# A change to a kernel

A Trainium2 kernel in raw Bass. Each change is traced through the code before it is run; then its result is given, and at the end why.

## The inputs

The reference program's inputs, by name, type and shape:

~~~text
x: float32 [2, 512, 128]
ctx_768: float32 [2, 154, 96]
mask_BxS_bf1: bool [2, 512]
mask_BxS2_bf1: bool [2, 154]
mask_BxS2_bk0: bool [2, 154]
L0_attn_lower_bound: float32 [128]
L0_attn_W_in: float32 [128, 384]
L0_attn_W_out: float32 [128, 128]
L0_xattn_Wq: float32 [128, 128]
L0_xattn_Wk: float32 [96, 128]
L0_xattn_Wv: float32 [96, 128]
L0_xattn_W_film_in: float32 [128, 256]
L0_xattn_b_film_in: float32 [256]
L0_xattn_W_film_out: float32 [128, 256]
L0_xattn_b_film_out: float32 [256]
L0_xattn_g_norm_in: float32 [128]
L0_xattn_b_norm_in: float32 [128]
L0_xattn_g_norm_out: float32 [128]
L0_xattn_b_norm_out: float32 [128]
L0_xattn_g_ffn: float32 [128]
L0_xattn_b_ffn: float32 [128]
L0_xattn_W1: float32 [128, 512]
L0_xattn_b1: float32 [512]
L0_xattn_W2: float32 [512, 128]
L0_xattn_b2: float32 [128]
L0_xattn_log_dt: float32 [128]
L0_xattn_A_re: float32 [128, 64]
L0_xattn_A_im: float32 [128, 64]
L0_xattn_C_re: float32 [128, 64]
L0_xattn_C_im: float32 [128, 64]
L0_xattn_D_skip: float32 [128]
L0_xattn_mod_gate: float32 []
L0_ffn_in_proj_w: float32 [384, 128]
L0_ffn_in_proj_b: float32 [384]
L0_ffn_out_proj_w: float32 [128, 128]
L0_ffn_out_proj_b: float32 [128]
L0_ffn_ln1_g: float32 [128]
L0_ffn_ln1_b: float32 [128]
L0_ffn_ln2_g: float32 [128]
L0_ffn_ln2_b: float32 [128]
L0_ffn_wg: float32 [128, 8]
L0_ffn_w1: float32 [8, 128, 512]
L0_ffn_b1: float32 [8, 512]
L0_ffn_w2: float32 [8, 512, 128]
L0_ffn_b2: float32 [8, 128]
L1_attn_w_q: float32 [16, 128, 64]
L1_attn_w_k: float32 [16, 128, 64]
L1_attn_w_v: float32 [16, 128, 64]
L1_attn_w_o: float32 [1024, 128]
L1_xattn_ln_x_g: float32 [96]
L1_xattn_ln_x_b: float32 [96]
L1_xattn_ln_l_g: float32 [128]
L1_xattn_ln_l_b: float32 [128]
L1_xattn_qn_g: float32 [64]
L1_xattn_kn_g: float32 [64]
L1_xattn_Wq: float32 [128, 128]
L1_xattn_Wkv: float32 [256, 96]
L1_xattn_Wlkv: float32 [256, 128]
L1_xattn_Wo: float32 [128, 128]
L1_xattn_bo: float32 [128]
L1_ffn_gate_w: float32 [8, 128]
L1_ffn_w1: float32 [8, 128, 704]
L1_ffn_w2: float32 [8, 704, 128]
L1_ffn_w3: float32 [8, 128, 704]
~~~

## The kernel

This version passes the check below. Parts that the changes do not touch are left out, as marked.

~~~python
from contextlib import ExitStack
import concourse.bass as bass
import numpy as np
from concourse import mybir
F32 = mybir.dt.float32
BF16 = mybir.dt.bfloat16
U8 = mybir.dt.uint8
ALU = mybir.AluOpType
ACT = mybir.ActivationFunctionType
AX_X = mybir.AxisListType.X
P = 128
B, S, D = 2, 512, 128
T = B * S
NT = T // P
S2, DC = 154, 96
REST = S2 - P
EPS = 1e-5
NEG = -1.0e30
# ... lines 19 to 21 left out
H_X, DH_X, TOP = 4, 32, 32
N_ST, LOW, HIGH = 64, 32, 16
FF0, E0, CAP = 512, 8, 128
H_L, DK = 16, 64
PAIRS = H_L // 2
H_C = 2
KEYS = S2 + S
# ... lines 29 to 40 left out
PACK_LAT = [("expert_rank", 8), ("l_WkvT", 256), ("l_WqT", 128), ("l_WlkvT", 256), ("l_WoT", 128), ("ctx", 4 * DC), ("lx_g", 1),
# ... lines 42 to 44 left out
LINES = [("ffn_b2", 128), ("m_ob", 128), ("l_bo", 128), ("b_film", 512)]
def width(pack):
    return sum(n for _, n in pack)
def views(pack, ap):
    out, at = {}, 0
# ... lines 50 to 58 left out
def _build(nc, dram, ctx):
    semaphores = {}
    def sem(name):
        if name not in semaphores:
            semaphores[name] = ctx.enter_context(nc.semaphore(name))
        return semaphores[name]
    SB = ctx.enter_context(nc.sbuf_tensor("SB", [P, 53200], F32))
    PS = ctx.enter_context(nc.psum_tensor("PS", [P, 4096], F32))
    def bank(i, n=1):
        return PS[:, 512 * i:512 * (i + n)]
    class Space:
        def __init__(self, at, end):
            self.at, self.end = at, end
        def __call__(self, n, dtype=F32):
            a = SB[:, self.at:self.at + n]
            self.at += n
            assert self.at <= self.end, (self.at, self.end)
# ... lines 76 to 79 left out
    mix = views(PACK_MIX, keep(width(PACK_MIX)))
    lat = views(PACK_LAT, keep(width(PACK_LAT)))
    rows = {name: keep(128) for name in ROWS}
    lines = views(LINES, keep(sum(n for _, n in LINES)))
    mod_gate, text_mask = keep(1), keep(NT)
# ... lines 85 to 91 stand in the diff
    W = Space(stream.at, stream.at + 8792)
    ssm, dft, ffn = (views(pk, W(width(pk))) for pk in (PACK_SSM, PACK_DFT, PACK_FFN))
    exp_w = views(PACK_EXP, Space(stream.at, stream.at + 8792)(width(PACK_EXP)))
    W2 = Space(W.end, W.end + width(PACK_ATT))
    att = views(PACK_ATT, W2(width(PACK_ATT)))
    free_at = W2.end
    END = 53200
    ident = mix["ident"]
# ... lines 100 to 102 left out
        def follow(ins):
            count[0] += 1
            ins.then_inc(done, 1)
            engine.wait_ge(done, count[0])
        return follow
    norms = [0, 0]
    def norm(dve, follow, src, out, n=NT, first_half=None, prepare=None):
# ... lines 110 to 136 left out
    def turn_pe(pe, src, b0, wait, first_half=None):
        turns[0] += 1
        for t in range(NT):
# ... lines 140 to 143 left out
            ins = pe.transpose(PS[:, 512 * b0 + 128 * t:512 * b0 + 128 * t + 128], src[:, t, :], ident)
        ins.then_inc(sem("turned"), 1)
    def stay_warm(pe, n, b, moving=None):
        moving = mix["x"][:, 0:512] if moving is None else moving
        for _ in range(n):
            pe.matmul(bank(b)[:, 0:moving.shape[1]], ones, moving, start=True, stop=True)
    A = Space(END - 7 * T - 1, END)
    gate_v, gate_q, forget, keys, qk, carried, mixed = (A(T) for _ in range(7))
    one_less = A(1)
    def a_sp(sp):
        a0 = W.end - 8792
        n_table = 4 * N_ST + 1 + LOW + HIGH + 6
        sp.dma_start(SB[:, a0:a0 + n_table], dram["ssm"][:, 0:n_table]).then_inc(sem("table_in"), 16)
        sp.dma_start(SB[:, 0:T + 384 + 129], dram["mix"][:, 0:T + 384 + 129]).then_inc(sem("mix_in"), 16)
        sp.dma_start(SB[:, T + 513:width(PACK_MIX)], dram["mix"][:, T + 513:]).then_inc(sem("mix_in2"), 16)
        sp.dma_start(SB[:, a0 + n_table:a0 + width(PACK_SSM)], dram["ssm"][:, n_table:]).then_inc(sem("ssm_in"), 16)
        r0 = width(PACK_MIX) + width(PACK_LAT)
        sp.dma_start(SB[:, r0:r0 + 1024], dram["rows"].to_broadcast([P, 8 * D])).then_inc(sem("small_in"), 16)
        sp.dma_start(SB[0:1, r0 + 1024:r0 + 1024 + 896], dram["lines"]).then_inc(sem("small_in"), 16)
# ... lines 163 to 169 stand in the diff
        sp.dma_start(SB[:, a1:a1 + width(PACK_DFT)], dram["dft"]).then_inc(sem("dft_in"), 16)
        a2 = a1 + width(PACK_DFT)
        sp.dma_start(SB[:, a2:a2 + width(PACK_FFN)], dram["ffn"]).then_inc(sem("ffn_in"), 16)
# ... lines 173 to 179 stand in the diff
        pe.wait_ge(sem("mix_in"), 16)
        for m in range(3):
            for n in range(2):
                pe.matmul(bank(2 * m + n), mix["W_in"][:, 128 * m:128 * m + 128], mix["xT"][:, 512 * n:512 * n + 512],
                          start=True, stop=True).then_inc(sem("a_features"), 1)
        pe.wait_ge(sem("s_stack"), 1)
        for i in range(4):
            ins = pe.transpose(bank(7)[:, 128 * i:128 * i + 128], stack[:, 128 * i:128 * i + 128], ident)
        ins.then_inc(sem("s_stack_turned"), 1)
        pe.wait_ge(sem("mix_in2"), 16)
        stay_warm(pe, 2, 6)
# ... lines 191 to 196 left out
        stay_warm(pe, 2, 4)
# ... lines 198 to 203 left out
    def a_act(act):
# ... lines 205 to 210 left out
        act.activation(forget, bank(4, 2), ACT.Sigmoid, scale=-1.0).then_inc(sem("a_gates"), 1)
    def a_dve(dve, follow):
        dve.memset(ones, 1.0).then_inc(sem("ones_set"), 1)
# ... lines 214 to 226 left out
        dve.tensor_tensor(mixed[:, 512:], qk[:, 0:512], carried[:, 0:512], ALU.subtract).then_inc(sem("a_mixed"), 1)
# ... lines 228 to 233 left out
        norm(dve, follow, tiled(xsum), tiled(xs), first_half="stage_half", prepare=add).then_inc(sem("stage_done"), 1)
# ... lines 235 to 263 left out
    Bf.at = Late.at
# ... lines 265 to 269 left out
    def b_dve_stack(dve, follow):
# ... lines 271 to 280 left out
        dve.scalar_tensor_tensor(d_tab[:, 4 * N_ST:6 * N_ST], d_tab[:, 4 * N_ST:6 * N_ST], MAGIC,
                                 d_tab[:, 2 * N_ST:4 * N_ST], ALU.subtract, ALU.subtract).then_inc(sem("s_turns"), 1)
# ... lines 283 to 314 left out
    def b_dve_tables(dve, follow):
# ... lines 316 to 322 left out
        dve.scalar_tensor_tensor(low_k, low_k, MAGIC, low_r, ALU.subtract, ALU.subtract).then_inc(sem("s_angles"), 1)
# ... lines 324 to 342 left out
    def b_dve_skip(dve, follow):
        dve.wait_ge(sem("s_taps_copied"), 16)
        dve.wait_ge(sem("small_in"), SMALL)
# ... lines 346 to 359 left out
    def b_act_stack(act):
        act.wait_ge(sem("table_in"), 16)
        act.activation(d_dt, ssm["log_dt"], ACT.Exp).then_inc(sem("s_dt"), 1)
        act.wait_ge(sem("s_dta"), 1)
        act.activation(dt_(8), dt_(0), ACT.Exp).then_inc(sem("s_trig"), 1)
        act.wait_ge(sem("s_turns"), 1)
        act.activation(d_tab[:, 6 * N_ST:8 * N_ST], d_tab[:, 4 * N_ST:6 * N_ST], ACT.Sin, scale=-TWO_PI).then_inc(sem("s_trig"), 1)
# ... lines 367 to 373 left out
    def b_pool_sines(pool):
        pool.wait_ge(sem("s_tables"), 4)
        sines = lag(high_k[:, 2048:], HIGH)
        pool.tensor_tensor(sines, sines, v_T[:, :, None].to_broadcast([P, 128, HIGH]), ALU.mult).then_inc(sem("s_angles"), 1)
        pool.wait_ge(sem("s_angles"), 3)
    def b_act_tables(act):
        act.wait_ge(sem("s_rates"), 1)
        act.activation(low_e, low_e, ACT.Exp).then_inc(sem("s_tables"), 1)
        act.wait_ge(sem("s_angles"), 1)
        act.activation(low_k, low_k, ACT.Sin, scale=-TWO_PI, bias=ssm["quarter_angle"]).then_inc(sem("s_tables"), 1)
        act.wait_ge(sem("s_angles"), 2)
        act.activation(high_k[:, 0:2048], high_k[:, 0:2048], ACT.Sin, scale=-TWO_PI, bias=0.25 * TWO_PI).then_inc(sem("s_tables"), 1)
        act.activation(high_k[:, 2048:], high_k[:, 2048:], ACT.Sin, scale=-TWO_PI).then_inc(sem("s_tables"), 1)
        act.wait_ge(sem("s_rates"), 2)
        act.activation(high_e, high_e, ACT.Exp).then_inc(sem("s_tables"), 1)
# ... lines 389 to 396 left out
    def b_pe_pre(pe):
# ... lines 398 to 407 left out
        for b in range(B):
            pe.matmul(bank(b), V_T[:, S2 * b:S2 * b + 128], film_w, start=True, stop=True).then_inc(sem("x_vf"), 1)
        for b in range(B):
            pe.matmul(bank(6 + b)[0:REST, :], V_T[:, S2 * b + 128:S2 * b + S2], film_w, start=True, stop=True).then_inc(sem("x_vf"), 1)
        pe.wait_ge(sem("x_small_in"), 8)
        turn_pe(pe, tiled(xs), 4, (sem("stage_done"), 1), (sem("stage_half"), 1))
    def b_act_pre(act):
        act.wait_ge(sem("x_kv"), 1)
        act.activation(K_T, bank(0)[:, 0:308], ACT.Copy, scale=float(1.0 / np.sqrt(DH_X))).then_inc(sem("x_kv_in"), 1)
        act.wait_ge(sem("x_kv"), 2)
        act.activation(V_T, bank(1)[:, 0:308], ACT.Copy).then_inc(sem("x_kv_in"), 1)
        for h in range(H_X):
            act.wait_ge(sem("x_scorer"), h + 1)
            act.activation(score_w.rearrange("p (b h g) -> p b h g", b=B, h=H_X)[:, :, h, :],
                           bank(2 + h)[:, 0:308].rearrange("p (b g) -> p b g", b=B), ACT.Copy).then_inc(sem("x_small_in"), 1)
        for b in range(B):
            act.wait_ge(sem("x_vf"), b + 1)
            act.activation(vf0[:, 512 * b:512 * b + 512], bank(b), ACT.Copy).then_inc(sem("x_small_in"), 1)
        act.wait_ge(sem("x_rest_clear"), 1)
        for b in range(B):
            act.wait_ge(sem("x_vf"), b + 3)
            act.activation(vf1[0:REST, 512 * b:512 * b + 512], bank(6 + b)[0:REST, :], ACT.Copy).then_inc(sem("x_small_in"), 1)
        act.wait_ge(sem("turned"), 1)
        act.activation(xsT, bank(4, 2), ACT.Copy).then_inc(sem("turned_in"), 1)
    def b_pool_pre(pool, follow):
        pool.wait_ge(sem("small_in"), SMALL)
# ... lines 434 to 468 left out
    def b_pe_attention(pe):
        pe.wait_ge(sem("turned_in"), 1)
        pe.wait_ge(sem("masks_in"), 1)
        pe.wait_ge(sem("ones_set"), 2)
        def score(t):
            if t >= 2:
                pe.wait_ge(sem("x_scores_in"), t - 1)
            b = t // (NT // B)
            for g in range(2):
                o = bank(2 * (t % 2) + g)[:, 0:2 * S2]
                pe.matmul(o, xsT[:, 128 * t:128 * t + 128], score_w[:, 4 * S2 * b + 2 * S2 * g:4 * S2 * b + 2 * S2 * g + 2 * S2],
                          start=True, stop=False)
                pe.matmul(o, ones_low, mask_low[:, 2 * S2 * b:2 * S2 * b + 2 * S2], start=False, stop=True)\
                  .then_inc(sem("x_scores"), 1)
# ... lines 483 to 589 left out
    def b_act_attention(act):
# ... lines 591 to 598 left out
        def exponentials(i):
# ... lines 600 to 602 left out
            bias = minus_max[:, i:i + 1]
            act.activation(all_exp[i % 4], scores(i), ACT.Exp, bias=bias).then_inc(sem("x_exp"), 1)
            act.wait_ge(sem("x_selected"), i + 1)
            act.activation(rest_exp[i % 4], left[i % 4], ACT.Exp, bias=bias).then_inc(sem("x_exp"), 1)
            at = slice(TOP * i, TOP * i + TOP)
            act.activation(best_exp[:, at], best[:, at], ACT.Exp, bias=bias, accum_out=total[:, i:i + 1]).then_inc(sem("x_exp"), 1)
        def diagonals(t):
# ... lines 610 to 612 left out
            for h in range(H_X):
                i = H_X * t + h
                act.activation(diag[h], ident, ACT.Copy, scale=share[:, i:i + 1]).then_inc(sem("x_diag"), 1)
        def film_in(t):
            act.wait_ge(sem("x_film"), t + 1)
            act.activation(film[:, 512 * t:512 * t + 512], bank(6 + t % 2), ACT.Copy).then_inc(sem("x_film_in"), 1)
# ... lines 619 to 643 left out
    def attn_in(act, t):
# ... lines 645 to 647 left out
        act.activation(attn0[:, 128 * t:128 * t + 128], bank(4 + t % 2)[:, 0:128], ACT.Copy).then_inc(sem("x_attn_in"), 1)
        act.activation(attn1[0:REST, 128 * t:128 * t + 128], bank(4 + t % 2)[0:REST, 128:256], ACT.Copy).then_inc(sem("x_attn_in"), 1)
    def b_pool_attention(pool, follow):
        for i in range(STEPS):
# ... lines 652 to 660 left out
            pool.tensor_tensor(probs[i % 8], all_exp[i % 4], rest_exp[i % 4], ALU.subtract).then_inc(sem("x_probs"), 1)
# ... lines 662 to 677 left out
    def b_pe_ssm(pe):
# ... lines 679 to 692 left out
        pe.wait_ge(sem("turned_in"), 2)
# ... lines 694 to 702 left out
        for t in range(NT):
            pe.matmul(PS[:, 3072 + 128 * t:3072 + 128 * t + 128], ones[0:1, :], lines["ffn_b2"][0:1, :], start=True, stop=False)
            for k in range(4):
                ins = pe.matmul(PS[:, 3072 + 128 * t:3072 + 128 * t + 128], gelu[:, T * k + 128 * t:T * k + 128 * t + 128],
# ... lines 707 to 709 left out
    def b_act_ssm(act):
        act.wait_ge(sem("turned"), 2)
        act.wait_ge(sem("ffn_in"), 16)
        act.wait_ge(sem("f_inner_kept"), 1)
        act.activation(hT, bank(4, 2), ACT.Identity, scale=ffn["ffn_g"], bias=ffn["ffn_b"]).then_inc(sem("turned_in"), 1)
        for k in range(4):
            act.wait_ge(sem("f_hidden"), k + 1)
            act.activation(gelu[:, T * k:T * k + T], bank(2 * (k % 2), 2), ACT.Gelu, bias=ffn["ffn_b1"][:, k:k + 1])\
# ... lines 718 to 724 stand in the diff
        dve.wait_ge(sem("u_affine"), 1)
        late = slice(NT // 2, NT)
        follow(dve.tensor_tensor(tiled(u)[:, late], tiled(u_n)[:, late], fv[:, late, 0], ALU.mult))
        dve.tensor_tensor(tiled(u)[:, late], tiled(u)[:, late], fv[:, late, 1], ALU.add).then_inc(sem("s_u_late"), 1)
        two = lambda a, j: a[:, None, 128 * j:128 * j + 128].to_broadcast([P, 2, 128])
        bd = lambda a: a.rearrange("p (b d) -> p b d", b=2)
        for j in range(4):
            dve.wait_ge(sem("s_spectra"), j + 1)
            re, im = bd(bank(j)[:, 0:256]), bd(bank(4 + j)[:, 0:256])
            at = slice(256 * j, 256 * j + 256)
            dve.tensor_tensor(bd(Y_re[:, at]), re, two(taps_re, j), ALU.mult)
            dve.tensor_tensor(bd(prod_a[:, at]), im, two(taps_im2, j), ALU.mult)
            dve.tensor_tensor(bd(Y_im[:, at]), im, two(taps_re2, j), ALU.mult)
            follow(dve.tensor_tensor(bd(prod_b[:, at]), re, two(taps_im2, j), ALU.mult))
            dve.tensor_tensor(Y_re[:, at], Y_re[:, at], prod_a[:, at], ALU.subtract)
            dve.tensor_tensor(Y_im[:, at], Y_im[:, at], prod_b[:, at], ALU.add).then_inc(sem("s_product"), 1)
        dve.memset(dft["dft_sin"].rearrange("p (c l) -> p c l", c=4)[:, 1:4, 0:1], 0.0).then_inc(sem("s_product"), 1)
        dve.wait_ge(sem("s_conv"), 4)
        y = PS[:, 0:2048].rearrange("p (c b d) -> p c b d", c=4, b=4)
# ... lines 744 to 750 left out
        norm(dve, follow, tiled(inner), tiled(inner_n), first_half="f_half").then_inc(sem("f_normed"), 1)
# ... lines 752 to 758 left out
        follow(norm(dve, follow, tiled(xsum), tiled(xn), prepare=add))
        follow(dve.tensor_tensor(tiled(xn), tiled(xn), every(rows["g_out"]), ALU.mult))
        follow(dve.tensor_tensor(xsum, xn, u_n, ALU.add))
        norm(dve, follow, tiled(xsum), tiled(xs), first_half="stage_half").then_inc(sem("stage_done"), 1)
# ... lines 763 to 778 left out
    def c_sp(sp):
        sp.wait_ge(sem("s_product"), 5)
        sp.wait_ge(sem("f_normed"), 1)
        sp.dma_start(SB[:, mha_at:mha_at + width(PACK_MHA)], dram["mha"]).then_inc(sem("mha_in"), 16)
        sp.dma_start(SB[:, selection_at:selection_at + 8192], dram["moe"]).then_inc(sem("moe_in"), 16)
    def c_pe(pe):
# ... lines 785 to 802 left out
        pe.wait_ge(sem("turned_in"), 3)
# ... lines 804 to 829 left out
        pe.wait_ge(sem("turned_in"), 4)
# ... lines 831 to 836 left out
        pe.matmul(bank(6)[:, 0:NT * E0], ones, by_tile, start=False, stop=True).then_inc(sem("g_counted"), 1)
# ... lines 838 to 857 left out
    def c_act(act):
        act.wait_ge(sem("c_merged"), 1)
        act.activation(merged, bank(2, 2), ACT.Copy).then_inc(sem("c_merged_in"), 1)
        act.wait_ge(sem("turned"), 3)
        act.activation(xsT, bank(0, 2), ACT.Copy).then_inc(sem("turned_in"), 1)
        act.wait_ge(sem("c_qkv"), 2)
        act.activation(d_k, bank(4), ACT.Copy).then_inc(sem("c_v_in"), 1)
        act.wait_ge(sem("c_qkv"), 3)
        act.activation(d_v, bank(5), ACT.Copy).then_inc(sem("c_v_in"), 1)
        act.wait_ge(sem("c_qkv"), 4)
        act.activation(v_1, bank(6), ACT.Identity, bias=mha["b_v"]).then_inc(sem("c_v_in"), 1)
        act.wait_ge(sem("c_scores"), 1)
        act.activation(attended, bank(0, 2), ACT.Sigmoid, scale=float(1.0 / np.sqrt(DH_X))).then_inc(sem("c_v_in"), 1)
        act.wait_ge(sem("turned"), 4)
        act.activation(y1T, bank(0, 2), ACT.Identity, scale=mha["ln1_g"], bias=mha["ln1_b"]).then_inc(sem("turned_in"), 1)
        act.wait_ge(sem("g_hot"), 1)
        act.activation(g_cand, g_logit, ACT.Exp).then_inc(sem("g_exp"), 1)
        act.wait_ge(sem("g_coef_turned"), 1)
        act.activation(coef_T[0:E0, :], PS[0:E0, 0:1024], ACT.Copy).then_inc(sem("g_coef_in"), 1)
    def c_dve(dve, follow):
        every = lambda a: a[:, None, :].to_broadcast([P, NT, 128])
        dve.wait_ge(sem("turned_in"), 3)
        dve.wait_ge(sem("c_merged"), 2)
        dve.tensor_tensor(merged_bias[0:E0, :], bank(4)[0:E0, 0:128], mha["m_b2"][0:E0, :], ALU.add).then_inc(sem("c_merged_in"), 1)
        dve.tensor_tensor(d_x, xsT[:, 0:512], xsT[:, 512:], ALU.subtract).then_inc(sem("c_dx"), 1)
# ... lines 883 to 888 left out
        two = lambda a: a[:, None, :].to_broadcast([P, 2, 512])
# ... lines 890 to 892 left out
        def add(k):
            c = slice(512 * k, 512 * k + 512)
            dve.wait_ge(sem("c_out"), k + 1)
            follow(dve.tensor_tensor(xsum[:, c], xs[:, c], bank(6 + k), ALU.add))
        norm(dve, follow, tiled(xsum), tiled(xn), first_half="c_half", prepare=add).then_inc(sem("c_normed"), 1)
        dve.wait_ge(sem("c_normed"), 1)
# ... lines 899 to 905 stand in the diff
        follow(dve.tensor_copy(g_logit, bank(5)[:, 0:NT * E0]))
        follow(dve.tensor_reduce(g_max, te(g_logit), AX_X, ALU.max))
        follow(dve.tensor_tensor(te(g_logit), te(g_logit), eight(g_max), ALU.subtract))
        follow(dve.tensor_scalar(g_cand, g_logit, 0.0, None, ALU.is_equal))
        follow(dve.tensor_tensor(te(g_cand), te(g_cand), lat["expert_rank"][:, None, :].to_broadcast([P, NT, E0]), ALU.mult))
# ... lines 911 to 921 left out
        follow(dve.reciprocal(g_sum, g_sum))
# ... lines 923 to 929 left out
        for t in range(0, NT, 2):
            dve.wait_ge(sem("c_expert"), t + 2)
            for e in range(E0):
                for k in (t, t + 1):
# ... lines 934 to 937 left out
                    dve.scalar_tensor_tensor(o, PS[:, 1024 * (k % 4) + 128 * e:1024 * (k % 4) + 128 * e + 128],
# ... lines 939 to 944 left out
        norm(dve, follow, tiled(xsum), tiled(xs), first_half="stage_half").then_inc(sem("stage_done"), 1)
    D1 = Space(stream.at, stream.at + 8792)
# ... lines 947 to 949 left out
    expd = [D2(4096) for _ in range(2)]
    q_ring, k_ring = [D2(1024) for _ in range(3)], [D2(1024) for _ in range(3)]
    qb_ring, kb_ring = [D2(512, BF16) for _ in range(3)], [D2(512, BF16) for _ in range(3)]
    half_sum, key_sum, unit = D2(1024), D2(1024), D2(512)
    shift = [D2(8) for _ in range(2)]
    NP_ = B * PAIRS
# ... lines 956 to 961 stand in the diff
        turn_pe(pe, tiled(xs), 0, (sem("stage_done"), 3), (sem("stage_half"), 3))
        stay_warm(pe, 1, 7)
        pe.wait_ge(sem("turned_in"), 5)
        pe.wait_ge(sem("att_in"), 16)
# ... lines 966 to 976 left out
        def maxima(i, qt):
            n = 4 * i + qt
            if qt == 0:
                pe.wait_ge(sem("d_bf16"), 2 * i + 2)
                if i >= 1:
                    pe.wait_ge(sem("d_shift_in"), i)
            if n >= 1:
                pe.wait_ge(sem("d_max"), n)
            for h in range(2):
                ins = pe.matmul(bank(4 + h), two_heads(qb_ring[i % 3])[0:DK, h, 128 * qt:128 * qt + 128],
                                two_heads(kb_ring[i % 3])[0:DK, h, :], start=True, stop=True)
            ins.then_inc(sem("d_rough"), 1)
        def shifts(i):
            pe.wait_ge(sem("d_max"), 4 * i + 4)
            for h in range(2):
                ins = pe.transpose(bank(4)[0:4, 128 * h:128 * h + 128], shift[i % 2][:, 4 * h:4 * h + 4], ident)
            ins.then_inc(sem("d_shifts"), 1)
        def score(i, u):
            h, half = divmod(u, 2)
            n = 4 * i + u
            if u == 0:
                pe.wait_ge(sem("d_shift_in"), i + 1)
            if n >= 2:
                pe.wait_ge(sem("d_exp"), n - 1)
            for k in range(2):
                kt = 2 * half + k
                ins = pe.matmul(bank(2 * (n % 2) + k), two_heads(k_ring[i % 3])[0:DK + 4, h, 128 * kt:128 * kt + 128],
                                two_heads(q_ring[i % 3])[0:DK + 4, h, :], start=True, stop=True)
            ins.then_inc(sem("d_scores"), 1)
        def weigh(i, kt):
            b, pair = divmod(i, PAIRS)
            if kt == 0:
                pe.wait_ge(sem("d_exp"), 4 * i + 4)
                if i >= 1:
                    pe.wait_ge(sem("d_headed"), i)
            for h in range(2):
                v = value[:, 1024 * (4 * b + kt) + 128 * pair + DK * h:1024 * (4 * b + kt) + 128 * pair + DK * h + DK]
                ins = pe.matmul(bank(6)[DK * h:DK * h + DK, :], v, expd[i % 2][:, 2048 * h + 512 * kt:2048 * h + 512 * kt + 512],
                                start=(kt == 0), stop=(kt == 3))
            if kt == 3:
                ins.then_inc(sem("d_weighed"), 1)
        def sums(i):
            pe.wait_ge(sem("d_key_sum"), i + 1)
            if i == NP_ - 3:
                pe.wait_ge(sem("e_ctx_T"), 1)
            if i == NP_ - 2:
                pe.wait_ge(sem("e_ctx_kv_in"), 2)
            if i + 3 < NP_:
                pe.wait_ge(sem("d_qk_in"), 4 * (i + 4))
            else:
                pe.wait_ge(sem("d_unit"), i)
            for h in range(2):
                ins = pe.matmul(bank(7)[DK * h:DK * h + DK, :], ones[:, 0:DK], two_heads(key_sum)[:, h, :], start=True, stop=True)
            ins.then_inc(sem("d_sums"), 1)
        def context(half):
            if half == 0:
                pe.wait_ge(sem("d_unit"), NP_ - 2)
# ... lines 1034 to 1058 left out
        for i in range(NP_ + 1):
            now, ahead, before = i < NP_, i + 1 < NP_, i >= 1
            for u in range(4):
# ... lines 1062 to 1073 left out
                if i == NP_ - 2 and u == 1:
                    pe.wait_ge(sem("e_ctx_n"), 1)
                    pe.wait_ge(sem("d_unit"), NP_ - 3)
# ... lines 1077 to 1085 left out
        for t in range(NT):
# ... lines 1087 to 1089 left out
            for pair in range(PAIRS):
                at = 512 * (PAIRS * b + pair) + 128 * c
# ... lines 1092 to 1095 left out
    def d_act(act):
        act.wait_ge(sem("turned"), 5)
        act.activation(xsT, bank(0, 2), ACT.Copy).then_inc(sem("turned_in"), 1)
        def rows_in(i, which):
            ring, low, s = (k_ring, kb_ring, 1.0) if which else (q_ring, qb_ring, DK ** -0.5)
            if i >= 3:
                act.wait_ge(sem("d_scores"), 4 * (i - 2))
# ... lines 1103 to 1107 left out
            act.activation(low[i % 3][0:DK, :], ring[i % 3][0:DK, :], ACT.Copy).then_inc(sem("d_bf16"), 1)
        def exp(i, u):
            if i >= 2 and u == 0:
                act.wait_ge(sem("d_weighed"), i - 1)
                act.wait_ge(sem("d_key_sum"), i - 1)
            act.wait_ge(sem("d_scores"), 4 * i + u + 1)
            act.activation(expd[i % 2][:, 1024 * u:1024 * u + 1024], bank(2 * (u % 2), 2), ACT.Exp).then_inc(sem("d_exp"), 1)
        for k in range(4):
            rows_in(k // 2, k % 2)
            act.wait_ge(sem("d_v"), 2 * k + 1)
            act.activation(value[:, 2048 * k:2048 * k + 1024], bank(0, 2), ACT.Copy).then_inc(sem("d_v_even"), 1)
        for i in range(NP_):
            for u in range(4):
# ... lines 1121 to 1123 left out
                if i == NP_ - 2 and u == 1:
                    act.wait_ge(sem("e_ctx_turned"), 1)
                    act.activation(ctx_T[0:DC, :], bank(7)[0:DC, :], ACT.Identity, scale=lat["lx_g"][0:DC, :],
                                   bias=lat["lx_b"][0:DC, :]).then_inc(sem("e_ctx_T"), 1)
                if i == NP_ - 1 and u < 2:
                    act.wait_ge(sem("e_ctx_kv"), u + 1)
                    act.activation(ctx_kv[:, 512 * u:512 * u + 512], bank(7), ACT.Copy).then_inc(sem("e_ctx_kv_in"), 1)
    def d_pool(pool):
        pool.wait_ge(sem("stage_done"), 3)
        for r in k_ring:
            pool.memset(r[DK:DK + 4, :], 1.0).then_inc(sem("d_ones"), 1)
    def d_dve(dve, follow):
# ... lines 1136 to 1138 left out
        def maximum(i, qt):
            n = 4 * i + qt
            dve.wait_ge(sem("d_rough"), n + 1)
            if qt == 0 and i >= 2:
                dve.wait_ge(sem("d_shifts"), i - 1)
            dve.tensor_reduce(shift[i % 2][:, qt:qt + 5:4], two_heads(bank(4, 2)), AX_X, ALU.max, negate=True)\
               .then_inc(sem("d_max"), 1)
        def shift_in(i):
            dve.wait_ge(sem("d_shifts"), i + 1)
            if i >= 3:
                dve.wait_ge(sem("d_scores"), 4 * (i - 2))
            per_tile = lambda a: a.rearrange("p (h c) -> p h c", h=2)[:, :, None, :].to_broadcast([4, 2, 4, 128])
            own = ident[0:4, None, 0:4, None].to_broadcast([4, 2, 4, 128])
            dve.tensor_tensor(q_ring[i % 3][DK:DK + 4, :].rearrange("p (h t c) -> p h t c", h=2, t=4),
                              per_tile(bank(4)[0:4, 0:256]), own, ALU.mult).then_inc(sem("d_shift_in"), 1)
        def key_sums(i, h):
            dve.wait_ge(sem("d_exp"), 4 * i + 2 * h + 2)
            if h == 0 and i >= 1:
                dve.wait_ge(sem("d_sums"), i)
# ... lines 1158 to 1173 left out
        for i in range(NP_ + 1):
# ... lines 1175 to 1184 left out
            if ahead:
                maximum(i + 1, 3)
            if ahead:
                shift_in(i + 1)
            if before:
                dve.wait_ge(sem("d_sums"), i)
                dve.reciprocal(unit, bank(7)).then_inc(sem("d_unit"), 1)
            if before:
                dve.wait_ge(sem("d_weighed"), i)
                dve.wait_ge(sem("d_unit"), i)
                dve.tensor_tensor(headed[:, 512 * (i - 1):512 * i], bank(6), unit, ALU.mult).then_inc(sem("d_headed"), 1)
        def add(k):
            c = slice(512 * k, 512 * k + 512)
            dve.wait_ge(sem("d_out"), k + 1)
            follow(dve.scalar_tensor_tensor(xsum[:, c], xs[:, c], 2.0, bank(k), ALU.mult, ALU.add))
        norm(dve, follow, tiled(xsum), tiled(xs), first_half="stage_half", prepare=add).then_inc(sem("stage_done"), 1)
    E_ = Space(W2.end, END)
    qkv = E_(NT * 384)
# ... lines 1203 to 1234 stand in the diff
        stay_warm(pe, 1, 5)
        pe.wait_ge(sem("turned_in"), 6)
        wide = SB[:, lat_at + 264:lat_at + 264 + 384]
        for t in range(NT):
            if t >= 2:
# ... lines 1240 to 1242 left out
        stay_warm(pe, 11, 5)
        pe.wait_ge(sem("e_scaled"), 1)
        for t in range(NT):
            pe.transpose(PS[:, 128 * t:128 * t + 128], qkv[:, 384 * t:384 * t + 128], ident)
            ins = pe.transpose(PS[:, 1024 + 128 * t:1024 + 128 * t + 128], qkv[:, 384 * t + 128:384 * t + 256], ident)
        for i in range(4):
# ... lines 1249 to 1302 stand in the diff
        for t in range(NT):
            act.wait_ge(sem("e_qkv"), t + 1)
# ... lines 1305 to 1335 stand in the diff
        norm(dve, follow, tiled(xs), tiled(xn), first_half="e_half").then_inc(sem("e_normed"), 1)
        def scale(a, n, w, r0):
            for i in range(n):
                k = a[:, i, :].rearrange("p (g k) -> p g k", k=DK)
                r = rnorm[:, r0 + w * i:r0 + w * i + w][:, :, None].to_broadcast([P, w, DK])
                ins = dve.tensor_tensor(k, k, r, ALU.mult)
            return ins
        def square_norms(a, sq, n, w, r0):
# ... lines 1344 to 1346 left out
            follow(dve.tensor_reduce(r, sq.rearrange("p i (g k) -> p (i g) k", k=DK), AX_X, ALU.add))
            dve.tensor_scalar(r, r, 1.0 / DK, 1e-16, ALU.mult, ALU.max).then_inc(sem("e_norm2"), 1)
        dve.wait_ge(sem("e_ctx_kv_in"), 2)
        ck = ctx_kv.rearrange("p (i w) -> p i w", w=256)[:, :, 0:128]
        square_norms(ck, ctx_squares, 4, 2, 32)
        qk = qkv.rearrange("p (t w) -> p t w", w=384)[:, :, 0:256]
        for k in range(4):
            dve.wait_ge(sem("e_qkv_in"), 2 * k + 2)
            square_norms(qk[:, 2 * k:2 * k + 2], squares[:, 512 * k:512 * k + 512], 2, 4, 8 * k)
            if k == 0:
                dve.wait_ge(sem("e_rnorm"), 1)
                scale(ck, 4, 2, 32)
            else:
                dve.wait_ge(sem("e_rnorm"), k + 1)
# ... lines 1361 to 1379 stand in the diff
    F_ = Space(W2.end, END)
    hidden = [F_(FCH * T) for _ in range(2)]
    silu = [F_(512) for _ in range(3)]
    logits, marks, hot1, hot2, e_logits, weight = (F_(NT * E1_LIVE) for _ in range(6))
# ... lines 1384 to 1387 left out
    def f_pe(pe):
        stay_warm(pe, 5, 2)
        turn_pe(pe, tiled(xs), 0, (sem("stage_done"), 5), (sem("stage_half"), 5))
        stay_warm(pe, 1, 5)
        pe.wait_ge(sem("turned_in"), 7)
        for t in range(NT):
            ins = pe.matmul(bank(6)[:, 4 * t:4 * t + 4], xsT[:, 128 * t:128 * t + 128], lat["gate_T"], start=True, stop=True)
# ... lines 1395 to 1426 left out
    def f_act(act):
        act.wait_ge(sem("turned"), 7)
        act.activation(xsT, bank(0, 2), ACT.Copy).then_inc(sem("turned_in"), 1)
        act.wait_ge(sem("top2_shifted"), 1)
        act.activation(e_logits, logits, ACT.Exp).then_inc(sem("top2_exp"), 1)
# ... lines 1432 to 1437 left out
    def f_dve(dve, follow):
# ... lines 1439 to 1452 left out
        dve.tensor_tensor(by_token(logits), by_token(logits), each(peak), ALU.subtract).then_inc(sem("top2_shifted"), 1)
# ... lines 1454 to 1494 left out
        norm(dve, follow, tiled(xsum), tiled(xs), first_half="stage_half", prepare=add_last).then_inc(sem("stage_done"), 1)
    block = ctx.enter_context(nc.Block())
    @block.sync
    def _(sp):
# ... lines 1499 to 1502 left out
        for b, half_done in enumerate((sem("stage_half"), sem("stage_done"))):
            sp.wait_ge(half_done, 6)
            sp.dma_start(out[:, b], tiled(xs)[:, 4 * b:4 * b + 4]).then_inc(sem("out_written"), 16)
        sp.wait_ge(sem("out_written"), 32)
    @block.tensor
    def _(pe):
# ... lines 1509 to 1517 left out
    def _(act):
# ... lines 1519 to 1528 left out
    def _(pool):
        follow = chain(pool, "pool_step")
# ... lines 1531 to 1539 left out
        for _ in range(3):
            pool_rstd(pool)
        for _ in range(3):
# ... lines 1543 to 1549 left out
    def _(dve):
        follow = chain(dve, "dve_step")
# ... lines 1552 to 1561 left out
def _constants():
    n = np.arange(512)
    turn = 2.0 * np.pi * ((n[:, None] * n[None, :]) % 1024) / 1024.0
# ... lines 1565 to 1576 left out
        "earlier": p[:, None] < p[None, :], "low_lags": np.tile(np.arange(LOW), (128, 1)),
# ... lines 1578 to 1581 left out
def _layout(i):
# ... lines 1583 to 1595 left out
    qkv = i["L0_ffn_in_proj_b"]
# ... lines 1597 to 1628 left out
    for key, pack in PACKS.items():
        a = np.zeros((128, width(pack)), np.float32)
        at = 0
# ... lines 1632 to 1660 left out
~~~

## The check

Each version is built for the chip and then run in the instruction-level simulator with its race detector on. The run must end, and the outputs must be finite and agree with the reference within bounds. A version can fail by a data race, a semaphore race, a deadlock, NaN or inf, wrong values, a read of memory that it has not written, or a refusal by the build. The simulator fills memory that was never written with NaN and refuses most reads of bytes that still belong to an earlier tile.

## Change 1, to the kernel above

~~~diff
--- before.py
+++ after.py
@@ -85,7 +85,8 @@
     ones, minus_half, stats, moments = keep(128), keep(40), keep(NT * 6), keep(NT * 2)
     variance, rstd = keep(NT), keep(NT)
     bytes_in = keep(1000).bitcast(U8)
-    text_bytes, ctx_bytes, key_bytes = bytes_in[:, 0:NT], bytes_in[0:1, 1024:1024 + B * S2], bytes_in[0:1, 2048:2048 + B * S2]
+    text_bytes, ctx_bytes = bytes_in[:, 0:NT], bytes_in[0:1, 1024:1024 + B * S2]
+    key_bytes, key_columns = [bytes_in[r:r + 1, 2048:2048 + B * S2] for r in (0, DK)], bytes_in[:, NT:NT + 2 * B]
     ones_low = keep(64).bitcast(BF16)[0:1, :]
     stream = Space(keep.at, keep.at + 4096)
     xs, xsT, xn, xsum = (stream(T) for _ in range(4))
@@ -163,7 +164,7 @@
         sp.dma_start(mod_gate, dram["mod_gate"].to_broadcast([P, 1])).then_inc(sem("small_in"), 16)
         sp.dma_start(text_bytes, dram["text_mask"]).then_inc(sem("small_in"), 16)
         sp.dma_start(ctx_bytes, dram["ctx_mask"]).then_inc(sem("small_in"), 16)
-        sp.dma_start(key_bytes, dram["key_mask"]).then_inc(sem("small_in"), 16)
+        sp.dma_start(key_bytes[0], dram["key_mask"]).then_inc(sem("small_in"), 16)
         sp.dma_start(film_line, dram["lines"][:, 384:896]).then_inc(sem("small_in"), 16)
         sp.dma_start(skip_line, dram["d_skip"]).then_inc(sem("small_in"), 16)
         a1 = a0 + width(PACK_SSM)
@@ -173,7 +174,12 @@
         sp.dma_start(SB[:, W2.end - width(PACK_ATT):W2.end], dram["att"]).then_inc(sem("att_in"), 16)
         l0 = width(PACK_MIX)
         sp.dma_start(SB[:, l0:l0 + width(PACK_LAT)], dram["lat"]).then_inc(sem("lat_in"), 16)
-    SMALL = 16 * 8
+        sp.dma_start(key_bytes[1], dram["key_mask"]).then_inc(sem("lat_in"), 16)
+        for b in range(B):
+            for c, (k, n) in enumerate(((S2 * b, P), (S2 * b + P, REST))):
+                sp.dma_start(key_columns[0:n, 2 * b + c:2 * b + c + 1], dram["key_mask"][:, k:k + n].rearrange("o k -> k o"))\
+                  .then_inc(sem("lat_in"), 16)
+    SMALL, LAT = 16 * 8, 16 * 6
     def a_pe(pe):
         pe.wait_ge(sem("ones_set"), 2)
         stay_warm(pe, 10, 7, ones)
@@ -718,7 +724,7 @@
                .then_inc(sem("f_gelu"), 1)
     def b_dve_ssm(dve, follow):
         fv = film.rearrange("p (t k d) -> p t k d", t=NT, k=4)
-        dve.wait_ge(sem("lat_in"), 16)
+        dve.wait_ge(sem("lat_in"), LAT)
         c4 = lat["ctx"].rearrange("p (i d) -> p i d", d=DC)
         norm(dve, follow, c4, c4, 4).then_inc(sem("e_ctx_n"), 1)
         dve.wait_ge(sem("x_film_in"), NT)
@@ -899,7 +905,7 @@
         follow(dve.tensor_tensor(tiled(y1), tiled(xn), every(rows["n1_g"]), ALU.mult))
         follow(dve.tensor_tensor(tiled(y1), tiled(y1), every(rows["n1_b"]), ALU.add))
         follow(dve.tensor_tensor(tiled(y1_bias), tiled(xs), every(rows["n2_b"]), ALU.add))
-        dve.wait_ge(sem("lat_in"), 16)
+        dve.wait_ge(sem("lat_in"), LAT)
         dve.wait_ge(sem("g_logits"), 1)
         te = lambda a: a.rearrange("p (t e) -> p t e", t=NT)
         eight = lambda a: a[:, :, None].to_broadcast([P, NT, E0])
@@ -956,6 +962,8 @@
     ctx_n, ctx_T, ctx_kv = lat["ctx"], xn[:, 0:512], att["w_v"]
     def two_heads(a):
         return a.rearrange("p (h n) -> p h n", h=2)
+    def head(h):
+        return slice(DK * h, DK * h + DK)
     def d_pe(pe):
         pe.wait_ge(sem("c_added"), E0 * (NT - 2))
         stay_warm(pe, 17, 2)
@@ -1203,32 +1211,52 @@
     squares, ctx_squares = E_(NT * 256), E_(512)
     norm2, rnorm = E_(40), E_(40)
     latT = E_(T)
-    q_T, k_T = E_(T), E_(B * KEYS)
-    weights = [E_(KEYS) for _ in range(3)]
-    neg_max, w_sum, w_unit = E_(16), E_(16), E_(16)
-    turned_w = [E_(768) for _ in range(2)]
+    KT = 6
+    q_T, k_T = E_(T), E_(B * KT * 128)
+    q_16, k_16 = E_(T // 2, BF16), E_(B * KEYS // 2, BF16)
+    weights = [E_(KT * 1024) for _ in range(B)]
+    e_shift, e_shift_rows = [E_(128) for _ in range(B)], [E_(256, BF16) for _ in range(B)]
+    e_own, e_ones = E_(4), E_(64, BF16)
+    weight_sum, e_unit = [E_(1024) for _ in range(B)], [E_(512) for _ in range(B)]
     heads_T = E_(T)
     q_gain = E_(1)
-    mask_row, mask_low_e = E_(B * 333)[0:1, :], E_(B * 167, BF16)[0:1, 0:B * 333]
+    mask_col, mask_row, mask_16 = E_(2 * B), E_(B * S2), E_(B * 333 // 2, BF16)
     HALF = KEYS // 2
-    EI = B * 4 * H_C
     lat_at = width(PACK_MIX)
     def e_sp(sp):
         sp.wait_ge(sem("stage_done"), 4)
         sp.dma_start(SB[:, stream.at:stream.at + width(PACK_EXP)], dram["exp"]).then_inc(sem("exp_in"), 16)
     def e_pool(pool, follow):
         pool_rstd(pool)
-        follow(pool.memset(mask_row, 0.0))
-        m = mask_row.rearrange("p (b k) -> p b k", b=B)[:, :, 0:S2]
-        follow(pool.tensor_copy(m, key_bytes.rearrange("p (b k) -> p b k", b=B)))
-        follow(pool.tensor_scalar(m, m, 1.0, None, ALU.subtract))
-        follow(pool.tensor_scalar(m, m, -NEG, None, ALU.mult))
-        pool.tensor_copy(mask_low_e, mask_row).then_inc(sem("e_mask"), 1)
-        pool.wait_ge(sem("e_mask"), 1)
+        pool.memset(e_ones, 1.0).then_inc(sem("e_mask"), 1)
+        for shift_of in e_shift:
+            pool.memset(shift_of, 0.0).then_inc(sem("e_mask"), 1)
+        pool.wait_ge(sem("lat_in"), LAT)
+        follow(pool.memset(mask_col, 0.0))
+        follow(pool.memset(mask_16, 0.0))
+        by_chunk = lambda a: a.rearrange("p (b c) -> p b c", b=B)
+        follow(pool.tensor_copy(by_chunk(mask_col)[:, :, 0], by_chunk(key_columns)[:, :, 0]))
+        follow(pool.tensor_copy(by_chunk(mask_col)[0:REST, :, 1], by_chunk(key_columns)[0:REST, :, 1]))
+        follow(pool.tensor_scalar(mask_col, mask_col, 1.0, None, ALU.subtract))
+        follow(pool.tensor_scalar(mask_col, mask_col, -NEG, None, ALU.mult))
+        for h in range(H_C):
+            row = mask_row[DK * h:DK * h + 1, :]
+            follow(pool.tensor_copy(row, key_bytes[h]))
+            follow(pool.tensor_scalar(row, row, 1.0, None, ALU.subtract))
+            follow(pool.tensor_scalar(row, row, -NEG, None, ALU.mult))
+            pool.tensor_copy(mask_16[DK * h:DK * h + 1, :].rearrange("p (b k) -> p b k", b=B)[:, :, 0:S2],
+                             row.rearrange("p (b k) -> p b k", b=B)).then_inc(sem("e_mask"), 1)
+        pool.wait_ge(sem("e_mask"), 5)
         for k in range(5):
             a, z = (32, 40) if k == 0 else (8 * k - 8, 8 * k)
             pool.wait_ge(sem("e_norm2"), k + 1)
             pool.tensor_tensor(rnorm[:, a:z], norm2[:, a:z], minus_half[:, a:z], ALU.pow).then_inc(sem("e_rnorm"), 1)
+        for u in range(1, KT):
+            pool.wait_ge(sem("d_exp"), 4 * NP_ + u + 1)
+            if u >= 2:
+                pool.wait_ge(sem("e_first_sum"), u - 1)
+            pool.tensor_tensor(weight_sum[0], weight_sum[0] if u >= 2 else weights[0][:, 0:1024],
+                               weights[0][:, 1024 * u:1024 * u + 1024], ALU.add).then_inc(sem("e_first_sum"), 1)
     def e_pe(pe):
         stay_warm(pe, 11, 5)
         turn_pe(pe, tiled(xn), 0, (sem("e_normed"), 1), (sem("e_half"), 1))
@@ -1249,54 +1277,88 @@
             ins = pe.transpose(bank(4)[:, 128 * i:128 * i + 128], ctx_kv[:, 256 * i:256 * i + 128], ident)
         ins.then_inc(sem("e_qk_turned"), 1)
         stay_warm(pe, 2, 5)
-        pe.wait_ge(sem("e_qk_T"), 4)
-        pe.wait_ge(sem("e_mask"), 1)
-        def score(i):
-            b, qt, h = i // 8, i // 2 % 4, i % 2
-            r = slice(DK * h, DK * h + DK)
-            if i >= 2:
-                pe.wait_ge(sem("e_exp"), i - 1)
-            pe.matmul(bank(2 * (i % 2))[:, 0:HALF], ones_low, mask_low_e[:, HALF * b:HALF * b + HALF], start=True, stop=False)
-            for n in range(2):
-                ins = pe.matmul(bank(2 * (i % 2) + n)[:, 0:HALF], q_T[r, 512 * b + 128 * qt:512 * b + 128 * qt + 128],
-                                k_T[r, KEYS * b + HALF * n:KEYS * b + HALF * n + HALF], start=(n == 1), stop=True)
-            ins.then_inc(sem("e_scores"), 1)
-        def turn(i):
-            pe.wait_ge(sem("e_weights"), i + 1)
-            if i >= 1:
-                pe.wait_ge(sem("e_weights_T"), 2 * i)
-            w = weights[i % 3]
-            for c in range(5):
-                at = 0 if c == 0 else S2 + 128 * (c - 1)
-                pe.transpose(PS[:, 2048 + 128 * c:2048 + 128 * c + 128], w[:, at:at + 128], ident)
-            pe.transpose(PS[0:REST, 2048 + 640:2048 + 768], w[:, 128:S2], ident).then_inc(sem("e_turned"), 1)
-        def weigh(i):
-            b, qt, h = i // 8, i // 2 % 4, i % 2
-            pe.wait_ge(sem("e_weights_T"), 2 * i + 2)
-            o = bank(6 + b)[DK * h:DK * h + DK, 128 * qt:128 * qt + 128]
-            w = turned_w[i % 2]
-            c0 = 512 * b + 128 + DK * h
-            pe.matmul(o, ctx_kv[:, c0:c0 + DK], w[:, 0:128], start=True, stop=False)
-            pe.matmul(o, ctx_kv[0:REST, c0 + 256:c0 + 256 + DK], w[0:REST, 640:768], start=False, stop=False)
-            for c in range(4):
-                v0 = 384 * (4 * b + c) + 256 + DK * h
-                ins = pe.matmul(o, qkv[:, v0:v0 + DK], w[:, 128 * (c + 1):128 * (c + 2)], start=False, stop=(c == 3))
-            ins.then_inc(sem("e_weighed"), 1)
-        for i in range(EI + 3):
-            if i < EI:
-                score(i)
-            if 2 <= i < EI + 2:
-                turn(i - 2)
-            if i >= 3:
-                weigh(i - 3)
-        stay_warm(pe, 1, 5)
-        pe.wait_ge(sem("e_heads"), 1)
-        for t in range(NT):
-            o = PS[:, 128 * t:128 * t + 128]
-            pe.matmul(o, ones[0:1, :], lines["l_bo"][0:1, :], start=True, stop=False)
-            ins = pe.matmul(o, heads_T[:, 128 * t:128 * t + 128], lat["l_WoT"], start=False, stop=True)
-            if t % (NT // 2) == NT // 2 - 1:
-                ins.then_inc(sem("e_out"), 1)
+        pe.wait_ge(sem("e_mask"), 5)
+        def maxima(b, qt):
+            n = 4 * b + qt
+            first = 0 if b == 0 and qt % 2 == 0 else 4
+            pe.wait_ge(sem("e_qk_16"), 3 * b + 3)
+            if b == 0 and qt >= 2:
+                pe.wait_ge(sem("d_max"), 4 * NP_ + qt - 1)
+            if b == 1:
+                pe.wait_ge(sem("d_max"), 4 * NP_ + n)
+                pe.wait_ge(sem("d_shift_in"), NP_ + 1)
+            for h in range(H_C):
+                pe.matmul(bank(first + 2 * h)[:, 0:HALF], e_ones[head(h), :], mask_16[head(h), HALF * b:HALF * b + HALF],
+                          start=True, stop=False)
+            for half in range(2):
+                for h in range(H_C):
+                    ins = pe.matmul(bank(first + 2 * h + half)[:, 0:HALF], q_16[head(h), 512 * b + 128 * qt:512 * b + 128 * qt + 128],
+                                    k_16[head(h), KEYS * b + HALF * half:KEYS * b + HALF * half + HALF],
+                                    start=(half == 1), stop=True)
+            ins.then_inc(sem("d_rough"), 1)
+        def shifts(b):
+            pe.wait_ge(sem("d_max"), 4 * NP_ + 4 * b + 4)
+            pe.transpose(bank(7)[:, 0:128], e_shift[b], ident).then_inc(sem("d_shifts"), 1)
+        def score(b, u):
+            n = KT * b + u
+            if u == 0:
+                pe.wait_ge(sem("d_shift_in"), NP_ + b + 1)
+                pe.wait_ge(sem("e_qk_T"), 3 * b + 3)
+            if n >= 2:
+                pe.wait_ge(sem("d_exp"), 4 * NP_ + n - 1)
+            for h in range(H_C):
+                pe.matmul(bank(2 * (n % 2) + h), k_T[head(h), 128 * n:128 * n + 128], q_T[head(h), 512 * b:512 * b + 512],
+                          start=True, stop=False)
+            for h in range(H_C):
+                ins = pe.matmul(bank(2 * (n % 2) + h), e_ones[head(h), :], e_shift_rows[b][head(h), :], start=False, stop=True)
+            ins.then_inc(sem("d_scores"), 1)
+        def weigh(b, u):
+            pe.wait_ge(sem("d_exp"), 4 * NP_ + KT * b + u + 1)
+            for h in range(H_C):
+                at = 256 * (2 * b + u) + 128 + DK * h if u < 2 else 384 * (4 * b + u - 2) + 256 + DK * h
+                v = (ctx_kv if u < 2 else qkv)[:, at:at + DK]
+                ins = pe.matmul(bank(4 + b)[head(h), :], v, weights[b][:, 1024 * u + 512 * h:1024 * u + 512 * h + 512],
+                                start=(u == 0), stop=(u == KT - 1))
+            if u == KT - 1:
+                ins.then_inc(sem("d_weighed"), 1)
+        def sums(b):
+            last = [weight_sum[b]]
+            if b == 0:
+                pe.wait_ge(sem("e_first_sum"), KT - 1)
+            else:
+                pe.wait_ge(sem("e_second_sum"), KT - 2)
+                pe.wait_ge(sem("d_exp"), 4 * NP_ + KT * B)
+                last.append(weights[b][:, 1024 * (KT - 1):1024 * KT])
+            for k, a in enumerate(last):
+                for h in range(H_C):
+                    ins = pe.matmul(bank(6 + b)[head(h), :], ones[:, 0:DK], two_heads(a)[:, h, :],
+                                    start=(k == 0), stop=(k == len(last) - 1))
+            ins.then_inc(sem("d_sums"), 1)
+        def out(b):
+            pe.wait_ge(sem("e_heads"), b + 1)
+            for t in range(4 * b, 4 * b + 4):
+                o = PS[:, 128 * t:128 * t + 128]
+                pe.matmul(o, ones[0:1, :], lines["l_bo"][0:1, :], start=True, stop=False)
+                ins = pe.matmul(o, heads_T[:, 128 * t:128 * t + 128], lat["l_WoT"], start=False, stop=True)
+            ins.then_inc(sem("e_out"), 1)
+        for qt in range(4):
+            maxima(0, qt)
+        shifts(0)
+        for u in range(KT):
+            score(0, u)
+            if u < 4:
+                maxima(1, u)
+        shifts(1)
+        for u in range(KT):
+            score(1, u)
+            weigh(0, u)
+        sums(0)
+        sums(1)
+        for u in range(KT):
+            weigh(1, u)
+        out(0)
+        stay_warm(pe, 1, 2)
+        out(1)
     def e_act(act):
         act.wait_ge(sem("turned"), 6)
         act.activation(latT, bank(0, 2), ACT.Identity, scale=lat["ll_g"], bias=lat["ll_b"]).then_inc(sem("turned_in"), 1)
@@ -1305,31 +1367,17 @@
             act.activation(qkv[:, 384 * t:384 * t + 384], bank(6 + t % 2)[:, 0:384], ACT.Copy).then_inc(sem("e_qkv_in"), 1)
         act.wait_ge(sem("e_qk_turned"), 1)
         act.wait_ge(sem("e_gain"), 1)
-        act.activation(q_T, bank(0, 2), ACT.Copy, scale=q_gain).then_inc(sem("e_qk_T"), 1)
-        k3 = k_T.rearrange("p (b k) -> p b k", b=B)
-        act.activation(k3[:, :, S2:], bank(2, 2).rearrange("p (b k) -> p b k", b=B), ACT.Copy, scale=lat["kn_g"])\
-           .then_inc(sem("e_qk_T"), 1)
-        c4 = bank(4).rearrange("p (b k) -> p b k", b=B)
-        act.activation(k3[:, :, 0:S2], c4[:, :, 0:S2], ACT.Copy, scale=lat["kn_g"]).then_inc(sem("e_qk_T"), 2)
-        def turned_in(i):
-            act.wait_ge(sem("e_turned"), i + 1)
-            if i >= 2:
-                act.wait_ge(sem("e_weighed"), i - 1)
-            w = turned_w[i % 2]
-            act.activation(w[:, 0:640], PS[:, 2048:2688], ACT.Copy).then_inc(sem("e_weights_T"), 1)
-            act.activation(w[0:REST, 640:768], PS[0:REST, 2688:2816], ACT.Copy).then_inc(sem("e_weights_T"), 1)
-        for i in range(EI + 2):
-            if i < EI:
-                act.wait_ge(sem("e_max"), i + 1)
-                if i >= 3:
-                    act.wait_ge(sem("e_turned"), i - 2)
-                s = bank(2 * (i % 2), 2).rearrange("p (n k) -> p n k", n=2)[:, :, 0:HALF]
-                act.activation(weights[i % 3].rearrange("p (n k) -> p n k", n=2), s, ACT.Exp, bias=neg_max[:, i:i + 1],
-                               accum_out=w_sum[:, i:i + 1]).then_inc(sem("e_exp"), 1)
-            if i >= 2:
-                turned_in(i - 2)
-        act.wait_ge(sem("e_weighed"), EI)
-        act.activation(heads_T, bank(6, 2), ACT.Copy).then_inc(sem("e_heads"), 1)
+        k3, c4 = k_T.rearrange("p (b k) -> p b k", b=B), bank(4).rearrange("p (b k) -> p b k", b=B)
+        for b in range(B):
+            act.activation(q_T[:, 512 * b:512 * b + 512], bank(b), ACT.Copy, scale=q_gain).then_inc(sem("e_qk_T"), 1)
+            act.activation(k3[:, b, 0:256], c4[:, b], ACT.Copy, scale=lat["kn_g"]).then_inc(sem("e_qk_T"), 1)
+            act.activation(k3[:, b, 256:], bank(2 + b), ACT.Copy, scale=lat["kn_g"]).then_inc(sem("e_qk_T"), 1)
+        for b in range(B):
+            for u in range(KT):
+                n = KT * b + u
+                act.wait_ge(sem("d_scores"), 4 * NP_ + n + 1)
+                act.activation(weights[b][:, 1024 * u:1024 * u + 1024], bank(2 * (n % 2), 2), ACT.Exp,
+                               bias=mask_col[:, 2 * b + u:2 * b + u + 1] if u < 2 else 0.0).then_inc(sem("d_exp"), 1)
     def e_dve(dve, follow):
         dve.wait_ge(sem("stage_done"), 4)
         dve.tensor_scalar(q_gain, lat["qn_g"], DK ** -0.5, None, ALU.mult).then_inc(sem("e_gain"), 1)
@@ -1361,19 +1409,54 @@
                 scale(qk[:, 2 * k - 2:2 * k], 2, 4, 8 * k - 8)
         dve.wait_ge(sem("e_rnorm"), 5)
         scale(qk[:, 6:8], 2, 4, 24).then_inc(sem("e_scaled"), 1)
-        for i in range(EI + 1):
-            if i < EI:
-                dve.wait_ge(sem("e_scores"), i + 1)
-                s = bank(2 * (i % 2), 2).rearrange("p (n k) -> p n k", n=2)[:, :, 0:HALF]
-                dve.tensor_reduce(neg_max[:, i:i + 1], s, mybir.AxisListType.XY, ALU.max, negate=True)\
-                   .then_inc(sem("e_max"), 1)
-            if i >= 1:
-                j = i - 1
-                dve.wait_ge(sem("e_exp"), j + 1)
-                follow(dve.reciprocal(w_unit[:, j:j + 1], w_sum[:, j:j + 1]))
-                dve.tensor_scalar(weights[j % 3], weights[j % 3], w_unit[:, j:j + 1], None, ALU.mult).then_inc(sem("e_weights"), 1)
+        follow(dve.tensor_tensor(e_own, ident[:, 0:4], ident[:, DK:DK + 4], ALU.add))
+        k3, k3_16 = k_T.rearrange("p (b k) -> p b k", b=B), k_16.rearrange("p (b k) -> p b k", b=B)
+        def low(b):
+            dve.wait_ge(sem("e_qk_T"), 3 * b + 1)
+            dve.tensor_copy(q_16[:, 512 * b:512 * b + 512], q_T[:, 512 * b:512 * b + 512]).then_inc(sem("e_qk_16"), 1)
+            dve.wait_ge(sem("e_qk_T"), 3 * b + 3)
+            dve.tensor_copy(k3_16[:, b, 0:S2], k3[:, b, 0:S2]).then_inc(sem("e_qk_16"), 1)
+            dve.tensor_copy(k3_16[:, b, S2:], k3[:, b, 256:]).then_inc(sem("e_qk_16"), 1)
+        def maximum(b, qt):
+            first = 0 if b == 0 and qt % 2 == 0 else 4
+            dve.wait_ge(sem("d_rough"), 4 * NP_ + 4 * b + qt + 1)
+            s = bank(first, 4).rearrange("p (h n k) -> p h n k", h=H_C, n=2)[:, :, :, 0:HALF]
+            dve.tensor_reduce(e_shift[b][:, qt:qt + DK + 1:DK], s, mybir.AxisListType.XY, ALU.max, negate=True)\
+               .then_inc(sem("d_max"), 1)
+        def shift_in(b):
+            dve.wait_ge(sem("d_shifts"), NP_ + b + 1)
+            dve.tensor_tensor(e_shift_rows[b].rearrange("p (t c) -> p t c", t=4),
+                              bank(7)[:, None, 0:128].to_broadcast([P, 4, 128]),
+                              e_own[:, :, None].to_broadcast([P, 4, 128]), ALU.mult).then_inc(sem("d_shift_in"), 1)
+        def heads(b):
+            dve.wait_ge(sem("d_weighed"), NP_ + b + 1)
+            dve.tensor_tensor(heads_T[:, 512 * b:512 * b + 512], bank(4 + b), e_unit[b], ALU.mult).then_inc(sem("e_heads"), 1)
+        def unit_of(b):
+            dve.wait_ge(sem("d_sums"), NP_ + b + 1)
+            follow(dve.reciprocal(e_unit[b], bank(6 + b)))
+        low(0)
+        dve.wait_ge(sem("e_mask"), 3)
+        for qt in range(4):
+            maximum(0, qt)
+            if qt == 1:
+                low(1)
+        shift_in(0)
+        for qt in range(4):
+            maximum(1, qt)
+        shift_in(1)
+        for u in range(1, KT - 1):
+            dve.wait_ge(sem("d_exp"), 4 * NP_ + KT + u + 1)
+            if u >= 2:
+                dve.wait_ge(sem("e_second_sum"), u - 1)
+            dve.tensor_tensor(weight_sum[1], weight_sum[1] if u >= 2 else weights[1][:, 0:1024],
+                              weights[1][:, 1024 * u:1024 * u + 1024], ALU.add).then_inc(sem("e_second_sum"), 1)
+        unit_of(0)
+        heads(0)
+        unit_of(1)
         def add(k):
             c = slice(512 * k, 512 * k + 512)
+            if k:
+                heads(1)
             dve.wait_ge(sem("e_out"), k + 1)
             follow(dve.tensor_tensor(xsum[:, c], xs[:, c], bank(k), ALU.add))
         norm(dve, follow, tiled(xsum), tiled(xs), first_half="stage_half", prepare=add).then_inc(sem("stage_done"), 1)
~~~

### Trace

1. Hunks in order.
   - `key_bytes` becomes a pair at partitions 0 and 64, and `key_columns` takes bytes 8..11 of `bytes_in`.
   - Six DMAs now count on `lat_in`, so `LAT` is 96. Two DVE waits move to `LAT`.
   - `head(h)` is added.
   - The stage E buffers are redone: `k_T` has 6 chunks of 128 per batch, and `q_16`, `k_16`, `e_shift`, `e_shift_rows`, `e_own`, `e_ones`, `mask_col` and `mask_16` are new.
   - `e_pool` builds the masks and sums batch 0.
   - `e_pe` gets `maxima`, `shifts`, `score`, `weigh`, `sums` and `out` over banks 0..7. It reuses `d_rough`, `d_max`, `d_shifts`, `d_shift_in`, `d_scores`, `d_exp`, `d_weighed` and `d_sums`.
   - `e_act` copies q and k per batch and takes exponentials by chunk.
   - `e_dve` makes bf16 copies, maxima, shifts, sums and heads.

2. Mask bytes. `text_bytes` holds bytes 0..7, `key_columns` bytes 8..11, `ctx_bytes` begins at 1024 and `key_bytes` at 2048, so none overlap. The `lat_in` increments are 1 (lat) + 1 (key row at partition 64) + 4 (columns) = 6 DMAs, or 96. Both printed waits on it in DVE code, and the Pool wait, use the total. `key_bytes[0]` stays under `small_in`; whether Pool reached its `SMALL` wait is answered by `pool.wait_ge(sem("small_in"), SMALL)` in `b_pool_pre`.

3. Mask values. `mask_col` starts at 0, gets 0/1 bytes, then minus 1, then times 1e30. Pad rows 26..127 of the second chunk keep 0 and become -1e30, so the exponential gives 0 there. `mask_16` is cleared, then rows 0 and 64 get columns 0:154 of each 333. With K=64 ones, the matmul sums one live row and 63 zero rows, which is correct. `e_mask` counts 1 + 2 + 2 = 5, and PE waits for 5.

4. Shapes. `k_T` has 1536 columns. Chunk n = 6b+u starts at 128n; context takes 0:256 of each 768 and self keys 256:768, matching the 512 columns of `bank(2 + b)`. `k_16` has 666 words, or 1332 bf16, equal to 2·666. `bank(4)` holds four complete 128-column transposes, so `c4[:, b]` with 256 columns reads only written PSUM. The pad rows of `ctx_kv` depend on left-out lines.

5. Shifts. `e_shift[b]` is cleared, and column qt + 64h gets the negated maximum. After the transpose, row 64h+qt holds it. `e_own` is 1 at (t, t) and (64+t, t), so each row block is selected by tile. The bf16 rounding of a shift is common to every key of a query and cancels in the quotient.

6. The turned q and k. PE transposes write q to banks 0 and 1, k to banks 2 and 3, and context keys to bank 4, then `e_qk_turned` rises. ACT then runs six copies, each adding 1 to `e_qk_T`: b=0 reads bank 0, bank 4 columns 0:256 and bank 2 (values 1, 2, 3); b=1 reads bank 1, bank 4 columns 256:512 and bank 3 (values 4, 5, 6). Who waits for 4 to 6 before these banks are overwritten?

7. The removed PE code had `pe.wait_ge(sem("e_qk_T"), 4)`, which followed every copy. The new PE code has `pe.wait_ge(sem("e_mask"), 5)` and then `maxima(0, 0)`. There n=0, first=0, and the only wait is `pe.wait_ge(sem("e_qk_16"), 3 * b + 3)`, that is 3. The conditional waits need qt ≥ 2 or b = 1.

8. `e_qk_16` reaches 3 at the end of `low(0)`. That function waits for `e_qk_T` 1, then `3 * b + 3` = 3. So PE knows of ACT copies 1 to 3 only. `low(1)`, which waits for 4 and 6, comes after `maximum(0, 1)` on DVE, thus later than `maxima(0, 0)`.

9. `maxima(0, 0)` writes `bank(first + 2 * h + half)`: banks 0 and 2 with mask and half 0, then banks 1 and 3 with half 1. Bank 1 is the source of ACT's fourth copy (`q_T[:, 512:1024]`) and bank 3 of its sixth. Could Pool's `e_mask` supply the edge? Pool's printed waits before it in `e_pool` are for `lat_in` and its own steps; none concern `e_qk_T`. ACT queue order holds only inside ACT. The PE write and the ACT read are therefore unordered, and in the same bank and quadrants.

10. `maxima(0, 1)` has n=1 and first=4, again waiting for only `e_qk_16` 3. It writes bank 4 while ACT's fifth copy of bank 4 is unordered with it. `maxima(0, 2)` and `maxima(0, 3)` wait for `d_max` 4·NP_+1 and +2, but banks 1, 3 and 4 have already been written. The later `pe.wait_ge(sem("e_qk_T"), 3 * b + 3)` in `score` also comes after.

11. How near in time? After copy 3, ACT still has reads of 512, 256 and 512 columns, while DVE has two k copies of 154 and 512 columns before PE starts. The last ACT read of bank 3 can easily meet the PE writes. The Trainium skill's PSUM page says a TensorE write and a ScalarE access to one bank and quadrant at once collide, and that nothing arbitrates.

12. Remaining places. `score(0, 0)` waits for `d_shift_in` NP_+1, which follows all batch 0 maxima; score banks alternate with `d_exp` n-1. `maxima(1, 0)` waits for the shift read of bank 7. `weigh(0, ·)` in bank 4 follows `shifts(1)`, hence all maxima; `sums(1)` in bank 7 follows `d_shift_in` NP_+2 through `score(1, 0)`. `out(0)` in bank 0 follows every exponential through `sums(1)`. Heads with different row groups go to different banks in `maxima` and `score`. These close. The Space total cannot be formed from the printed widths.

13. Weighing. No printed line gives a build refusal, a cycle or a wrong shape. The missing order between ACT's batch 1 copies from banks 1, 4 and 3 and the first two `maxima` calls stands on every schedule as an absent edge. Corrupted batch 1 q or k would be only its consequence. The forecast is that the race detector reports a PSUM race between PE and ACT first.

Verdict before the run: it fails with a data race (chance of passing: 5 in 100).

### Result

The version failed with a data race.

~~~text
PsumBankConflict: PSUM bank conflict (core 0): PE WRITE(PS) and the earlier Activation READ(PS) both use PSUM bank 1, partitions 0-31, and nothing orders them: the earlier instruction is Activation instruction #393 and engine PE is only synchronized with Activation instructions through #392.
Prior Instruction I-3109 : ACT Activation out=[dt.float32@SB_set+31460:[[53200, 128], [1, 512]]] in=[dt.float32@PS_set+512:[[4096, 128], [1, 512]], 0, dt.float32@SB_set+51906:[[53200, 128], [1, 1]], 0] func=ActivationFunctionType.Copy  update:S[e_qk_T]++1
Current Instruction I-1753 :  PE Matmult out=[dt.float32@PS_set+512:[[4096, 128], [1, 333]]] in=[dt.bfloat16@SB_set+68373:[[106400, 64], [1, 333]], dt.bfloat16@SB_set+67016:[[106400, 64], [1, 128]]] start_tensor_calc=True stop_tensor_calc=True tile_size=(64, 128) tile_position=(0, 0) 
~~~

## Trying a fix

Steps 9 and 10 found this fault. Matmult I-1753 is the 333-column write of `maxima(0, 0)` to bank 1. Activation I-3109, #393, is the fourth `e_qk_T` copy, reading that bank; PE knows only through #392, the third. One wait for six also covers banks 4 and 3.

~~~diff
--- before.py
+++ after.py
@@ -1278,4 +1278,5 @@
         ins.then_inc(sem("e_qk_turned"), 1)
         stay_warm(pe, 2, 5)
+        pe.wait_ge(sem("e_qk_T"), 3 * B)
         pe.wait_ge(sem("e_mask"), 5)
         def maxima(b, qt):
~~~

`3 * B` is 6, the count after all six copies, so PE is ordered after the reads of banks 0 to 4 before any `maxima` write. The copies need only `e_qk_turned`, raised earlier by PE, and `e_gain` from DVE, so no cycle arises, and no space or count changes. The reused banks and semaphores further on appear ordered when recounted; the risk left is a fault in that long tail, or in left-out lines, that this one hid. Chance of passing: 86 in 100.

The patched version passed the check.

The run confirms that the wait for six orders PE after all six copies and that the tail forecast as a risk passes; the patched version was not run on a chip. It cures the fault. It gives up the overlap of ACT's batch 1 copies with the first batch 0 maxima, though `maxima(0, 0)` does need the sixth copy, from bank 3. The `e_qk_T` wait in `score` is now redundant.

## Why change 1 failed

The deciding rule is the one that step 11 takes from the Trainium skill's PSUM page: two engines on one bank and quadrant need an order, and the chip does not arbitrate. The parent's removed `pe.wait_ge(sem("e_qk_T"), 4)` had covered all three of its copies. A chip could be harmed too if the two overlap: the page measures error 1004 and wrong data for colliding reads.

The trace in hindsight. Steps 7 to 9 decided it, and they hold. Step 9 leaned on the left-out body of `pool_rstd` when it denied an edge through `e_mask`; the message, with PE synchronized only through #392, settles that doubt. Step 10's second fault, `maxima(0, 1)` on bank 4 against the fifth copy, is not named by the message; the patched version orders that pair too, so no run showed it alone. Step 4's pad rows of `ctx_kv` rested on left-out lines. Step 12's closures agree with the printed code, and the patched version passed with those lines unchanged.

To carry over. When one wait for all copies out of PSUM is replaced by a per-batch wait, list every bank that the first new matmuls write and check that PE's waits, directly or through another engine, order each write after the last read of that bank in the quadrants written, and do not only cover the operands the matmuls consume.
